# A change to a kernel

A Trainium2 kernel in raw Bass. Each change is traced through the code before it is run; then its result is given, and at the end why.

## The inputs

From the reference program:

~~~python
kernel_name = 'mk_gnn_preln_d2_gnn_r64_76b543'
~~~

The reference program's inputs, by name, type and shape:

~~~text
x: float32 [50000, 256]
src: int32 [12500]
dst: int32 [12500]
edge_attr_16: float32 [12500, 16]
edge_attr_4: float32 [12500, 4]
L0_gnn_W: float32 [256, 256]
L0_gnn_b: float32 [256]
L1_gnn_W_up0: float32 [64, 64]
L1_gnn_W_up1: float32 [64, 64]
L1_gnn_M1: float32 [16, 64]
L1_gnn_M2: float32 [64, 64]
L1_gnn_M3: float32 [64, 64]
L1_gnn_M4: float32 [64, 256]
L1_gnn_W_lin0: float32 [64, 64]
L1_gnn_W_lin1: float32 [64, 64]
L1_gnn_Wsc0: float32 [64, 64]
L1_gnn_Wsc1: float32 [64, 64]
L1_gnn_Wc0: float32 [64, 5]
L1_gnn_Wc1: float32 [64, 4]
L1_gnn_WB0: float32 [64, 64]
L1_gnn_WB1: float32 [64, 64]
L1_gnn_gamma0: float32 [64]
L1_gnn_beta0: float32 [64]
L1_gnn_gamma1: float32 [64]
~~~

## The kernel

This version passes the check below. Parts that the changes do not touch are left out, as marked.

~~~python
# ... lines 1 to 3 stand in the diff
ALU = mybir.AluOpType
ACT = mybir.ActivationFunctionType
F32 = mybir.dt.float32
BF16 = mybir.dt.bfloat16
F16 = mybir.dt.float16
I32 = mybir.dt.int32
P = 128
N = 50000
E = 12500
D = 256
C = 64
R = 16
J = 4
NG = P * J
G = -(-N // NG)
TAIL = N - (G - 1) * NG
TAILP = TAIL // J
T = -(-E // P)
T += T % 2
S = T // 2
LASTP = E - (P - 1) * T
PAD = T - LASTP
ROW = D + 1
EDGES = P * T
EPS = 1e-5
INV3 = 3.0 ** -0.5
XS = 8
# ... lines 31 to 36 stand in the diff
    def at(self, d=0):
        return self.b * self.unroll + (self.u - d)
    def live(self, d=0):
        assert not self.looped or self.k >= d, "more steps have to come before the loop"
        return 0 <= self.k - d < self.n
    def slot(self, d, m):
        return (self.u - d) % m
    def even(self, d):
        return (self.u - d) % 2 == 0
    def half(self, d):
        return self.b * (self.unroll // 2) + (self.u - d) // 2
    def uses(self, d, m):
        return self.b * (self.unroll // m) + (self.u - d) // m + 1
def run(eng, n, skew, body, first=2, unroll=4):
    hi = n // unroll - (1 if n % unroll == 0 else 0)
    for s in range(first * unroll):
        body(Step(s // unroll, s % unroll, s, n, unroll))
    with eng.Fori(first, hi, 1) as b:
        for u in range(unroll):
            body(Step(b, u, first * unroll + u, n, unroll, looped=True))
    for s in range(hi * unroll, n + skew):
        body(Step(s // unroll, s % unroll, s, n, unroll))
def run_written_out(n, skew, body):
    for s in range(n + skew):
        body(Step(s // 4, s % 4, s, n, 4))
def run_groups(eng, skew, body):
    run(eng, G, skew, body, first=1, unroll=XS)
class Signal:
    def __init__(self, sem, base=0):
        self.sem, self.base = sem, base
def done(eng, sem, s, d=0, per=1):
    if s.live(d):
        eng.wait_ge(sem.sem, s.at(d) * per + (per + sem.base))
def landed(eng, slots, s, d=0, dmas=1):
    if s.live(d):
        one = slots[s.slot(d, len(slots))]
        eng.wait_ge(one.sem, s.uses(d, len(slots)) * (16 * dmas) + one.base)
def all_landed(eng, slots, n, dmas=1):
    for i, one in enumerate(slots):
        eng.wait_ge(one.sem, 16 * dmas * len(range(i, n, len(slots))) + one.base)
def reused(slots, n, count):
    return [Signal(one.sem, one.base + 16 * len(range(i, n, len(slots)))) for i, one in enumerate(slots)][:count]
class Chain:
    def __init__(self, eng, sem, per=0, i=0, marked=0):
        self.eng, self.sem, self.base, self.per, self.k = eng, sem.sem, i * per + sem.base, per, marked
    def mark(self, instruction):
        self.k += 1
        instruction.then_inc(self.sem, 1)
    def wait(self):
        self.eng.wait_ge(self.sem, self.base + self.k)
    def __call__(self, instruction):
        self.mark(instruction)
        self.wait()
    def end(self):
        assert self.k == self.per, self.k
def build(nc, x, src, dst, ea16, ea4, W, b, Wup0, Wup1, M1, M2, M3, M4, Wlin0, Wlin1, Wsc0, Wsc1,
          Wc0, Wc1, WB0, WB1, gamma0, beta0, gamma1, out):
    with ExitStack() as ctx:
        def sb(name, shape, dt=F32):
            return ctx.enter_context(nc.sbuf_tensor(name, shape, dt))
        def sem(name):
            return ctx.enter_context(nc.semaphore(name))
        def sems(name, n):
            return [Signal(sem(f"{name}{i}")) for i in range(n)]
        def named(prefix, names):
            return {n: Signal(sem(f"{prefix}_{n}")) for n in names.split()}
        def after(signals, names):
            return {n: Signal(signals[n].sem, signals[n].base + S) for n in names.split()}
        def dram(name, shape, dt=F32):
            return nc.dram_tensor(name, shape, dt, kind="Internal").ap()
        x1_tab = dram("x1_tab", [N + 3 * P, D])
        msg_tab = dram("msg_tab", [EDGES + 2 * P, D])
# ... lines 109 to 119 stand in the diff
        iota_h = sb("iota_h", [P, G * J], F16)
        trash_i = sb("trash_i", [P, 2, 2], I32)
# ... lines 122 to 208 stand in the diff
        slot_sum = sb("slot_sum", [P, 5 * C])
        fin = sb("fin", [P, 8, C])
        scale = sb("scale", [P, 4, C])
        bias = sb("bias", [P, C])
        bank = [ctx.enter_context(nc.psum_tensor(f"bank{i}", [P, 512], F32)) for i in range(8)]
# ... lines 214 to 221 stand in the diff
            return rows.rearrange("p (c x) -> p x c", x=3)
        def groups(table):
            return (table[0:(G - 1) * NG, :].rearrange("(g p j) d -> g p (j d)", p=P, j=J),
# ... lines 225 to 227 left out
        def group(table, s, d=0):
# ... lines 229 to 231 left out
        def rows_of(index):
            return bass.IndirectOffsetOnAxis(ap=index, axis=0)
# ... lines 234 to 239 left out
        for to, e, w in ((ea16_sb, ea16, R), (ea4_sb[:].rearrange("p t r -> p (t r)"), ea4, 4)):
# ... lines 241 to 246 left out
        for to, w0, w1 in ((up_w, Wup0, Wup1), (lin_w, Wlin0, Wlin1), (sc_w, Wsc0, Wsc1)):
# ... lines 248 to 260 left out
        pre = named("pre", "dve_chain consts edges mlp inputs prepared b3 list_cleared cleared deg root dinv dinv_out has_dst "
                           "in_column in_column_sb rank place list_in")
        cnt = named("cnt", "rbf onehot counted turned0 act0 layer1 act1 layer2 act2 layer3 act3 layer4 weights")
        tpw_out = sems("tpw_out", 2)
        p1 = named("p1", "chain_a chain_b chain_m chain_n stats1 root1 norm1 relu1 turned ht xw x1 stats2 root2 norm2 "
                         "relu2 gram")
        x_in, x1_out, list_out, node_in = sems("x_in", XS), sems("x1_out", 2), sems("list_out", 1), sems("node_in", 1)
        e1 = named("e1", "own others chain_a chain_b chain_c eq sidx coef stats root norm relu turned ht xw v "
                         "merged add")
        e1_got, e1_out = sems("e1_got", 4), sems("e1_out", 1)
        odd = {n: Signal(p1[n].sem, S * per) for n, per in (("chain_m", 1), ("chain_n", 2), ("stats2", 1), ("root2", 1),
                                                            ("norm2", 1), ("relu2", 1), ("gram", 1))}
        e2 = named("e2", "chain_d differences chain_m weighted up gram message")
        e2 |= after(e1, "own others eq sidx stats root norm relu turned ht merged add")
# ... lines 275 to 288 stand in the diff
                e3[chain] = Signal(e1[chain].sem, 2 * S * per)
        n_consts = []
        waited = {nc.gpsimd.engine: sem("waited_pool"), nc.tensor.engine: sem("waited_pe"),
                  nc.vector.engine: sem("waited_dve")}
        def settle(eng):
            eng.sem_inc(waited[eng.engine], 1)
# ... lines 295 to 299 left out
        def _(pool):
            g = nc.gpsimd
            n = [0]
            def const(instruction, wait=False):
                n[0] += 1
                instruction.then_inc(pre["consts"].sem, 1)
                if wait:
                    pool.wait_ge(pre["consts"].sem, n[0])
            const(g.memset(ident[:], 0.0), wait=True)
# ... lines 309 to 312 left out
            const(g.memset(later[:, 1, P:2 * P], 1.0), wait=True)
# ... lines 314 to 319 left out
            const(g.memset(node_ok[:], 1.0), wait=True)
# ... lines 321 to 329 left out
            for i, end in enumerate((N, EDGES)):
                const(g.iota(trash_i[:, i, :], pattern=[[P, 2]], base=end, channel_multiplier=1))
            const(g.iota(no_node[:], pattern=[[0, T]], base=N + 2 * P, channel_multiplier=0))
# ... lines 333 to 339 stand in the diff
            const(g.memset(eps_col[:], EPS))
            n_consts.append(n[0])
            def rbf_step(s):
                if s.live():
# ... lines 344 to 348 left out
                    g.tensor_copy(rbf[:, s.slot(0, 2), :, 0:R],
                                  ea16_sb[:, bass.ds(s.at() * (2 * R), 2 * R)].rearrange("p (a r) -> p a r", a=2)
                                  ).then_inc(cnt["rbf"].sem, 1)
            run(pool, S, 0, rbf_step)
            def pace(n):
                if n % 3 == 0 and n // 3 > 3:
                    pool.wait_ge(p1["x1"].sem, 2 * (n // 3 - 3))
# ... lines 356 to 362 left out
            pool.wait_ge(p1["x1"].sem, 2)
# ... lines 364 to 401 left out
            pool.wait_ge(p1["x1"].sem, 2 * (G - 4))
            run_written_out(S, 4, e1_step)
            all_landed(pool, e1_out, S, dmas=2)
            def e2_step(s):
# ... lines 406 to 408 left out
                if s.k == S:
                    pool.wait_ge(e3["relu"].sem, e3["relu"].base)
                    all_landed(pool, e2_got, S, dmas=2)
                    pool.wait_ge(pre["list_in"].sem, 16)
# ... lines 413 to 418 left out
            pool.wait_ge(pre["cleared"].sem, CLEARED)
            run_written_out(S, 5, e2_step)
            def e3_step(s):
# ... lines 422 to 445 stand in the diff
        def _(sp):
            for to, what in edge_loads:
                sp.dma_start(to, what).then_inc(pre["edges"].sem, 16)
            sp.wait_ge(pre["consts"].sem, n_consts[1])
            for to, what in loads:
                sp.dma_start(to, what).then_inc(pre["inputs"].sem, 16)
            sp.dma_start(list_tab.rearrange("(p a) d -> p (a d)", p=P), no_node[:]).then_inc(pre["list_cleared"].sem, 16)
            sp.dma_start(x1_tab[N + 2 * P:N + 3 * P, :], zeros[:, 0:D]).then_inc(pre["cleared"].sem, 16)
            for table, end in ((msg_tab, EDGES), (x1_tab, N)):
                sp.dma_start(table[end:end + 2 * P, :].rearrange("(p a) d -> p (a d)", p=P),
                             zeros[:, 0:2 * D]).then_inc(pre["cleared"].sem, 16)
            m = msg_tab[0:EDGES, :].rearrange("(p t) d -> p (t d)", t=T)
            def tpw_step(s):
# ... lines 459 to 462 left out
                if s.live():
                    n = 2 * D
                    sp.dma_start(m[:, bass.ds(s.at() * n, n)], zeros[:, 0:n]).then_inc(pre["cleared"].sem, 16)
            run(sp, S, 4, tpw_step)
            def p1_step(s):
                if s.live():
                    done(sp, p1["x1"], s, XS, per=2)
                    rows, n = group(x_groups, s)
                    sp.dma_start(big[0:n, s.slot(0, XS), 0:J * D], rows).then_inc(x_in[s.slot(0, XS)].sem, 16)
                if s.live(4):
                    done(sp, p1["x1"], s, 4, per=2)
                    rows, n = group(x1_groups, s, 4)
# ... lines 475 to 484 left out
            sp.wait_ge(p1["x1"].sem, 2 * G)
# ... lines 486 to 488 left out
            sp.dma_start(idx3[:, 0, :], list_tab.rearrange("(p t) d -> p (t d)", p=P)).then_inc(pre["list_in"].sem, 16)
# ... lines 490 to 498 left out
            def e3_step(s):
                if s.live():
                    done(sp, e3["m_turned"], s, 4)
                    sp.dma_start(msg_in[:, s.slot(0, 4)].rearrange("p a d -> p (a d)"),
                                 msg_rows[:, bass.ds(s.at() * (2 * D), 2 * D)]
                                 ).then_inc(msg_got[s.slot(0, 4)].sem, 16)
                    landed(sp, e3_got, s, 0, dmas=2)
                    sp.dma_start(edge_x[s.at()], xg[:, s.slot(0, 4)].rearrange("p a d -> p (a d)")
                                 ).then_inc(ex_out[s.slot(0, 4)].sem, 16)
# ... lines 508 to 517 stand in the diff
                    all_landed(sp, ex_out, S)
                if s.k < 4:
                    return
                if s.k == 4:
                    for name in ("relu", "m_turned"):
                        sp.wait_ge(e3[name].sem, e3[name].base + S)
                if s.live():
# ... lines 525 to 548 stand in the diff
            mm = nc.tensor.matmul
            layers = ((cnt["turned0"], bank[2]), (cnt["layer1"], bank[3]), (cnt["layer2"], bank[6]),
                      (cnt["layer3"], bank[7]))
# ... lines 552 to 584 left out
            pe.wait_ge(pre["b3"].sem, 1)
            done(pe, cnt["weights"], Step(0, S - 1, S - 1, S, 4))
            mm(bank[4][:, 0:2 * P], zeros[:, 0:P], zeros[:, 0:2 * P], start=True, stop=False)
            pe.wait_ge(pre["has_dst"].sem, 1)
# ... lines 589 to 596 left out
            last.then_inc(pre["rank"].sem, 1)
# ... lines 598 to 612 left out
                        pe.wait_ge(sm["ht"].sem, s.at(3) * 2 + q + 1)
# ... lines 614 to 617 left out
                    last.then_inc(sm["turned"].sem, 1)
# ... lines 619 to 628 left out
                            pe.wait_ge(p1["x1"].sem, s.at(3) * 2 + q + 1)
                        pe.wait_ge(p1["ht"].sem, s.at(2) * 2 + q + 1)
# ... lines 631 to 685 left out
            def e2_step(s):
# ... lines 687 to 697 left out
                if s.live(2):
# ... lines 699 to 708 left out
                    for i in range(2):
                        h, w = h2[:, s.slot(2, 2), i, :], hw[:, s.slot(2, 2), i, :]
                        add_product(gram0, i, w[:, 0:C], h[:, 0:C + 1])
                        for c in range(1, 4):
# ... lines 713 to 718 stand in the diff
                if s.live(2):
                    landed(pe, msg_got, s, 2)
                    done(pe, e3["mt"], s, 3)
                    turn(msg_in[:, s.slot(2, 4)], bank[1], e3["m_turned"])
                if s.live(2):
                    done(pe, e3["relu"], s, 2)
                    done(pe, e3["ht"], s, 3)
# ... lines 726 to 736 stand in the diff
                    done(pe, e3["b"], s, 4)
                    for k in range(4):
                        for a in range(2):
# ... lines 740 to 759 left out
            mm(bank[7][:, 0:2 * SUMS], zeros[:, 0:P], zeros[:, 0:2 * SUMS], start=False, stop=True
               ).then_inc(fs["grams_end"].sem, 1)
            pe.wait_ge(fs["grams"].sem, 1)
            for i in range(2):
                mm(bank[i][0:C, 0:C], g_sb[:, i, 1 - i:1 - i + C], sc_twice[:, i, :], start=True,
                   stop=True).then_inc(fs["products"].sem, 1)
            pe.wait_ge(fs["z"].sem, 1)
            mm(bank[2][:, 0:2 * C], ones[0:C, :], z_sb[0:C, 0:2].rearrange("p a c -> p (a c)"), start=True, stop=True)
# ... lines 768 to 773 stand in the diff
                if s.live(3):
                    for q in range(2):
# ... lines 776 to 786 stand in the diff
        def _(act):
            s_act = nc.scalar.activation
            act.wait_ge(pre["consts"].sem, n_consts[0])
            for to, what in mlp_loads:
                act.dma_start(to, what).then_inc(pre["mlp"].sem, 16)
            def count_step(s):
                if s.live():
                    done(act, cnt["turned0"], s, 0)
                    done(act, cnt["layer1"], s, 1)
                    nc.scalar.copy(mlp_t[:, 0, :], bank[2][:, 0:P]).then_inc(cnt["act0"].sem, 1)
                for i, from_ in ((1, bank[3]), (2, bank[6]), (3, bank[7])):
                    if s.live(i):
                        done(act, cnt[f"layer{i}"], s, i)
                        done(act, cnt[f"layer{i + 1}"], s, i + 1)
                        s_act(mlp_t[:, i, :], from_[:, 0:P], ACT.Silu).then_inc(cnt[f"act{i}"].sem, 1)
# ... lines 802 to 807 left out
                    last.then_inc(cnt["weights"].sem, 1)
            run(act, S, 4, count_step)
            act.wait_ge(pre["consts"].sem, n_consts[1])
            act.wait_ge(pre["deg"].sem, 1)
            s_act(deg[:], deg[:], ACT.Sqrt).then_inc(pre["root"].sem, 1)
# ... lines 813 to 815 left out
            def root(sm, which, k, a, n, s, d=0):
# ... lines 817 to 819 left out
            def relu_group(a, j, row):
                return s_act(h2b[:, a, j, 1:ROW], row, ACT.Relu, bias=rs[:, 1, a, 2, j:j + 1],
                             scale=rs[:, 1, a, 1, j:j + 1])
            def root_group(a):
                s_act(sd[:, 1, a, 0:J], mv[:, 1, a, 0:J, 1], ACT.Sqrt, bias=eps_col[:]).then_inc(p1["root2"].sem, 1)
            def p1_step(s):
                def relu1(j):
                    a = s.slot(1, 2)
                    return s_act(hb[:, a, j, :], xj(big, s.slot(1, XS), D)[:, j, :], ACT.Relu,
                                 bias=rs[:, 0, a, 1, j:j + 1], scale=rs[:, 0, a, 0, j:j + 1])
# ... lines 830 to 833 left out
                        act.wait_ge(p1["turned"].sem, s.at(2) * 2 + q + 1)
                        if s.live(3):
                            act.wait_ge(p1["xw"].sem, s.at(3) * 2 + q + 1)
                        nc.scalar.copy(ht[:, q, :], bank[q][:]).then_inc(p1["ht"].sem, 1)
# ... lines 838 to 866 left out
                               ).then_inc(sm["add"].sem, 1)
            def e1_step(s):
                if s.live(3):
# ... lines 870 to 873 left out
                    for i in range(2):
                        last = s_act(vb[:, a, i, :], bank[2][:, i * D:(i + 1) * D], ACT.Identity,
                                     scale=coef[:, s.slot(3, 4), i:i + 1])
# ... lines 877 to 880 left out
                    nc.scalar.copy(ht[:, 0, :], bank[0][:]).then_inc(e1["ht"].sem, 1)
# ... lines 882 to 887 left out
                if s.live(1):
# ... lines 889 to 891 left out
                    for i in range(2):
                        last = s_act(hg[:, a, i, :], xg[:, s.slot(1, 4), i, 0:D], ACT.Relu,
                                     bias=rs[:, 0, a, 1, i:i + 1], scale=rs[:, 0, a, 0, i:i + 1])
                    last.then_inc(e1["relu"].sem, 1)
# ... lines 896 to 907 left out
            def e2_step(s):
# ... lines 909 to 911 left out
                    nc.scalar.copy(ht[:, 0, :], bank[0][:]).then_inc(e2["ht"].sem, 1)
# ... lines 913 to 918 left out
                    last.then_inc(e2["relu"].sem, 1)
                if s.live():
                    root(e2, "", 0, s.slot(0, 2), 2, s)
                if s.live(1):
# ... lines 923 to 926 left out
                    for i in range(2):
                        last = s_act(difference[:, i, :], spread[s.slot(1, 2)][:, 0:2 * P], ACT.Square,
                                     bias=own[:, s.slot(1, 2), 2 + i:3 + i])
                    last.then_inc(e2["differences"].sem, 1)
                if s.live(1):
                    done(act, e2["relu"], s, 1)
                    for i in range(2):
                        last = s_act(hw[:, a, i, :], h2[:, a, i, 1:ROW], ACT.Identity,
                                     scale=node_edge[:, bass.ds(s.at(1) * 2 + i, 1), 1, 1])
# ... lines 936 to 938 left out
                          ).then_inc(e2["eq"].sem, 1)
# ... lines 940 to 942 left out
            def e3_step(s):
# ... lines 944 to 952 left out
                if s.live(2):
                    done(act, e3["m_turned"], s, 2)
                    done(act, e3["a_done"], s, 3)
                    nc.scalar.copy(mt, bank[1][:]).then_inc(e3["mt"].sem, 1)
                if s.live(2):
                    done(act, e3["turned"], s, 2)
                    done(act, e3["o_done"], s, 6)
                    nc.scalar.copy(ht[:, s.slot(2, 4), :], bank[0][:]).then_inc(e3["ht"].sem, 1)
                if s.live(5):
# ... lines 962 to 971 stand in the diff
                    done(act, e3["norm"], s, 1)
                    done(act, e3["turned"], s, 3)
                    for i in range(2):
                        last = relu_row(h2[:, a, i, 1:ROW], xg[:, s.slot(1, 4), i, :], rs[:, 0, a], i)
                    last.then_inc(e3["relu"].sem, 1)
# ... lines 977 to 979 left out
            def p2_step(s):
                a = s.slot(1, 2)
                if s.k == 2:
                    for i in range(2):
                        act.wait_ge(fs["var"].sem, i + 1)
                        s_act(fin[:, 6 + i, :], fin[:, 4 + i, :], ACT.Sqrt, bias=eps_col[:]
                              ).then_inc(fs["root"].sem, 1)
                if s.live(1):
                    done(act, p2["norm"], s, 1)
                    done(act, p2["turned"], s, 3, per=2)
                for q in range(2):
                    if s.live(1):
                        relu_row(hb[:, a, q, :], xj(big, s.slot(1, XS), D)[:, q, :], rs[:, 0, a], q)
                    if s.live(2):
                        act.wait_ge(p2["turned"].sem, s.at(2) * 2 + q + 1)
                        if s.live(4):
                            act.wait_ge(p2["y"].sem, s.at(4) * 2 + q + 1)
                        nc.scalar.copy(ht[:, 2 * s.slot(2, 2) + q, :], bank[q][:]).then_inc(p2["ht"].sem, 1)
                if s.live():
                    root(p2, "", 0, s.slot(0, 2), J, s)
                if s.live(1):
                    for j in range(2, J):
                        last = relu_row(hb[:, a, j, :], xj(big, s.slot(1, XS), D)[:, j, :], rs[:, 0, a], j)
                    last.then_inc(p2["relu"].sem, 1)
            run_groups(act, 2, p2_step)
        @block.vector
        def _(dve):
# ... lines 1007 to 1035 left out
            def three_parts(chain, f, bf, to):
                chain(v.tensor_copy(bf[:, 0, :], f[:, 0, :]))
                chain(v.tensor_tensor(f[:, 1, :], f[:, 0, :], bf[:, 0, :], ALU.subtract))
                chain(v.tensor_copy(bf[:, 1, :], f[:, 1, :]))
                chain(v.tensor_tensor(f[:, 2, :], f[:, 1, :], bf[:, 1, :], ALU.subtract))
                chain(v.tensor_copy(bf[:, 2, :], f[:, 2, :]))
                chain(v.tensor_scalar(to, bf[:, 0, :], ident[0:3, 0:1], None, ALU.mult))
                chain(v.scalar_tensor_tensor(out=to, in0=bf[:, 1, :], scalar=ident[0:3, 1:2], in1=to,
                                             op0=ALU.mult, op1=ALU.add))
                return v.scalar_tensor_tensor(out=to, in0=bf[:, 2, :], scalar=ident[0:3, 2:3], in1=to,
                                              op0=ALU.mult, op1=ALU.add)
# ... lines 1047 to 1065 left out
            v.tensor_copy(b3[0:3, D:2 * D], b3[0:3, 0:D]).then_inc(pre["b3"].sem, 1)
            dve.wait_ge(cnt["counted"].sem, S)
            ends, starts = bank[0][:, 0:G * J], bank[1][:, 0:G * J]
            v.tensor_scalar(has_dst[:], ends, 0.0, None, ALU.is_gt).then_inc(pre["has_dst"].sem, 1)
            v.tensor_scalar(deg[:], ends, 1.0, None, ALU.add).then_inc(pre["deg"].sem, 1)
# ... lines 1071 to 1080 left out
            dve.wait_ge(pre["root"].sem, 1)
            link(v.reciprocal(dinv, deg[:]))
            dve.wait_ge(pre["rank"].sem, 1)
# ... lines 1084 to 1114 left out
            def p1_step(s):
# ... lines 1116 to 1152 left out
                if s.live(2):
                    for q in range(2):
                        dve.wait_ge(p1["xw"].sem, s.at(2) * 2 + q + 1)
                        for i in range(2):
                            j = 2 * q + i
                            y, row = bank[2 + q][:, i * D:(i + 1) * D], xj(big, s.slot(2, XS), D)[:, j, :]
# ... lines 1159 to 1165 left out
                        last.then_inc(p1["x1"].sem, 1)
                if s.live():
                    norm = one_over(p1, s.slot(0, 2), J, s, 0)
# ... lines 1169 to 1184 left out
                last.then_inc(sm["eq"].sem, 1)
# ... lines 1186 to 1220 left out
            def e1_step(s):
# ... lines 1222 to 1232 left out
                if s.live(1):
                    norm = one_over(e1, s.slot(1, 2), 2, s, 1)
# ... lines 1235 to 1248 left out
                if s.live():
                    sums = edge_moments(e1, e1_got, s, 2)
# ... lines 1251 to 1261 left out
            def e2_step(s):
# ... lines 1263 to 1265 left out
                if s.live(1):
                    norm = one_over(e2, s.slot(1, 2), 2, s, 1)
# ... lines 1268 to 1279 left out
                if s.live():
                    sums = edge_moments(e2, e2_got, s, 2)
# ... lines 1282 to 1298 left out
                if message:
                    one.wait()
# ... lines 1301 to 1304 left out
                if message:
                    one.wait()
# ... lines 1307 to 1311 left out
                    v.tensor_tensor(m[:, :, 1:4, :], m[:, :, 1:4, :], outer[:], ALU.add)
                    one.wait()
                    v.scalar_tensor_tensor(out=m[:, :, 0, :], in0=tmp_b[:], scalar=INV3, in1=m[:, :, 0, :],
# ... lines 1315 to 1320 stand in the diff
                if s.live():
                    sums = edge_moments(e3, e3_got, s, 2)
                if s.live(1):
# ... lines 1324 to 1326 left out
                if s.live(3):
# ... lines 1328 to 1332 left out
                    t0, t1, vv, scaled = term[:, a, 0, :], term[:, a, 1, :], vvs[:, a, :], scaleds[:, a, :]
# ... lines 1334 to 1349 left out
            def statistics():
                one = Chain(dve, fs["chain"])
                dve.wait_ge(fs["grams_end"].sem, 1)
                dve.wait_ge(e3["summed"].sem, S)
                v.tensor_copy(g_sb[:, 0, :], gram0[:, 0:C + 1])
                v.tensor_copy(row_sb[:], bank[7][:, 0:5 * C])
                v.tensor_copy(g_sb[:, 1, 0:C], gram1[:, 0:C]).then_inc(fs["grams"].sem, 1)
                dve.wait_ge(fs["grams"].sem, 1)
                dve.wait_ge(fs["products"].sem, 2)
# ... lines 1359 to 1361 left out
                dve.wait_ge(fs["sums"].sem, 1)
# ... lines 1363 to 1373 left out
                v.tensor_tensor(fin[:, 4, :], fin[:, 1, :], fin[:, 4, :], ALU.subtract).then_inc(fs["var"].sem, 2)
                dve.wait_ge(fs["root"].sem, 2)
                one(v.reciprocal(fin[:, 6:8, :], fin[:, 6:8, :]))
                v.tensor_tensor(scale[:, 0, :], fin[:, 6, :], g_b[:, 0, :], ALU.mult)
                for k in range(1, 4):
                    last = v.tensor_tensor(scale[:, k, :], fin[:, 7, :], g_b[:, 2, :], ALU.mult)
                one(last)
                one(v.tensor_tensor(bias[:], fin[:, 0, :], scale[:, 0, :], ALU.mult))
# ... lines 1382 to 1387 stand in the diff
                    statistics()
                if s.live():
                    landed(dve, y_in, s)
                    sums = moments(p2, "chain_a", 0, [xj(big, s.slot(0, XS), D)[:, j, :] for j in range(J)], s)
                    mean_variance(p2, sums, "stats", 0, s.slot(0, 2), J)
                o, x1 = xj(x1b, s.slot(3, 2), D), xj(big, s.slot(3, XS), D)
                def add_scalars(q):
                    dve.wait_ge(p2["y"].sem, s.at(3) * 2 + q + 1)
                    y = bank[2 + q][:].rearrange("p (j d) -> p j d", j=2)
                    v.tensor_tensor(o[:, 2 * q:2 * q + 2, 0:C], y[:, :, 0:C], x1[:, 2 * q:2 * q + 2, 0:C], ALU.add)
                def add_vectors(q):
                    y = bank[2 + q][:].rearrange("p (j d) -> p j d", j=2)
                    v.tensor_tensor(o[:, 2 * q:2 * q + 2, C:D].rearrange("p j (c x) -> p j c x", x=3),
                                    y[:, :, C:D].rearrange("p j (x c) -> p j c x", x=3),
                                    x1[:, 2 * q:2 * q + 2, C:D].rearrange("p j (x c) -> p j c x", x=3), ALU.add
# ... lines 1403 to 1409 stand in the diff
                if s.live(3):
                    add_vectors(0)
                if s.live():
                    minus_mean(p2, norm, s.slot(0, 2), J)
                if s.live(3):
# ... lines 1415 to 1440 stand in the diff
        "L1_gnn_gamma1"]
def kernel(**inputs):
    import numpy as _np
# ... lines 1444 to 1456 left out
~~~

## The check

Each version is built for the chip and then run in the instruction-level simulator with its race detector on. The run must end, and the outputs must be finite and agree with the reference within bounds. A version can fail by a data race, a semaphore race, a deadlock, NaN or inf, wrong values, a read of memory that it has not written, or a refusal by the build. The simulator fills memory that was never written with NaN and refuses most reads of bytes that still belong to an earlier tile.

## Change 1, to the kernel above

~~~diff
--- before.py
+++ after.py
@@ -1,3 +1,4 @@
+import math
 from contextlib import ExitStack
 import concourse.bass as bass
 from concourse import mybir
@@ -31,6 +32,7 @@
 NOWHERE = 1 << 20
 SUMS = 5 * C // 2
 assert TAIL == TAILP * J and 0 < LASTP < T
+assert NG == 1 << 9 and (N + 2 * P) // NG >= G
 class Step:
     def __init__(self, b, u, k, n, unroll, looped=False):
         self.b, self.u, self.k, self.n, self.unroll, self.looped = b, u, k, n, unroll, looped
@@ -109,11 +111,20 @@
         list_tab = dram("list_tab", [EDGES, 1], I32)
         node_tab = dram("node_tab", [G * NG, 3])
         tpw_tab = dram("tpw_tab", [S, P, 2 * D])
-        edge_o = dram("edge_o", [S, P, 2 * D])
         edge_x = dram("edge_x", [S, P, 2 * D])
         x1_odd = dram("x1_odd", [S, P, J * D])
+        o_rows = sb("o_rows", [P, S, 2, D])
+        o_flat = o_rows[:].rearrange("p s a d -> p (s a d)")
+        cut = [0]
+        def under(shape):
+            n = math.prod(shape[1:])
+            part = o_flat[0:shape[0], cut[0]:cut[0] + n]
+            cut[0] += n
+            assert cut[0] <= S * 2 * D
+            names = "abcd"[:len(shape) - 1]
+            return part.rearrange(f"p ({' '.join(names)}) -> p {' '.join(names)}", **dict(zip(names, shape[1:])))
         ident = sb("ident", [P, P])
-        later = sb("later", [P, 2, 2 * P])
+        later = under([P, 2, 2 * P])
         ones = sb("ones", [P, P])
         ones_bf = sb("ones_bf", [P, P], BF16)
         eps_col = sb("eps_col", [P, 1])
@@ -122,87 +133,97 @@
         trash = sb("trash", [P, 2, 2])
         no_node = sb("no_node", [P, T], I32)
         rank_i = sb("rank_i", [P, T], I32)
-        rank = sb("rank", [P, T])
+        rank = under([P, T])
         rank_hi = sb("rank_hi", [P, G * J], I32)
-        has_dst = sb("has_dst", [P, G * J])
-        columns_later = sb("columns_later", [G, J, G * J])
+        has_dst = under([P, G * J])
+        columns_later = under([G, J, G * J])
         in_column = sb("in_column", [G, J])
         valid = sb("valid", [P, T])
         vm1 = sb("vm1", [P, T])
-        node_ok = sb("node_ok", [P, G * J])
+        node_ok = under([P, G * J])
         zeros = sb("zeros", [P, 2 * D])
-        w_sb = sb("w_sb", [P, 2, D])
-        b_f = sb("b_f", [3, 3, D])
+        w_sb = under([P, 2, D])
+        b_f = under([3, 3, D])
         b_bf = sb("b_bf", [3, 3, D], BF16)
         b3 = sb("b3", [P, 2 * D], BF16)
-        up_w = sb("up_w", [P, 2, P])
+        up_w = under([P, 2, P])
         lin_w = sb("lin_w", [P, 2, P])
         sc_w = sb("sc_w", [P, 2, P])
         wb_w = sb("wb_w", [P, 2, P])
         fin_w = sb("fin_w", [P, 2, P])
-        m_sb = sb("m_sb", [P, 3, P])
-        m4_sb = sb("m4_sb", [P, 4 * C])
+        m_sb = under([P, 3, P])
+        m4_sb = under([P, 4 * C])
         sc_twice = sb("sc_twice", [P, 2, C])
         cw = sb("cw", [P, 9])
         g_b = sb("g_b", [P, 3, C])
         idx3 = sb("idx3", [P, 3, T], I32)
-        src_c = sb("src_c", [P, T])
-        dst_c = sb("dst_c", [P, T])
-        src_f = sb("src_f", [P, T])
-        dst_f = sb("dst_f", [P, T])
-        src_delta = sb("src_delta", [P, T])
-        rank_delta = sb("rank_delta", [P, T])
+        src_c = under([P, T])
+        dst_c = under([P, T])
+        src_f = under([P, T])
+        dst_f = under([P, T])
+        src_delta = under([P, T])
+        rank_delta = under([P, T])
         int_a = sb("int_a", [P, T], I32)
         int_b = sb("int_b", [P, T], I32)
         lo_d, hi_d, lo_s, hi_s = (sb(n, [P, T]) for n in ("lo_d", "hi_d", "lo_s", "hi_s"))
-        last_in_pair = sb("last_in_pair", [P, T])
-        node_edge = sb("node_edge", [P, T, 2, 3])
-        ea16_sb = sb("ea16_sb", [P, T * R])
-        ea4_sb = sb("ea4_sb", [P, T, 4])
-        deg = sb("deg", [P, G * J])
-        of_node = sb("of_node", [P, G * J, 3])
-        dinv2 = sb("dinv2", [P, G * J])
-        alone = sb("alone", [P, G * J])
-        no_dst = sb("no_dst", [P, G * J])
+        last_in_pair = under([P, T])
+        node_edge = under([P, T, 2, 3])
+        ea16_sb = under([P, T * R])
+        ea4_sb = under([P, T, 4])
+        deg = under([P, G * J])
+        of_node = under([P, G * J, 3])
+        dinv2 = under([P, G * J])
+        alone = under([P, G * J])
+        no_dst = under([P, G * J])
         onehot = sb("onehot", [P, 2, 2, 2, P + G * J], BF16)
-        rbf = sb("rbf", [P, 2, 2, C])
-        mlp_t = sb("mlp_t", [P, 4, P])
-        tpb = sb("tpb", [P, 2, 2, 4, C])
+        rbf = under([P, 2, 2, C])
+        mlp_t = under([P, 4, P])
+        tpb = under([P, 2, 2, 4, C])
         big = sb("big", [P, XS, J * D])
         hb = sb("hb", [P, 2, J, D])
         ht = sb("ht", [P, 4, 4 * P])
         x1b = sb("x1b", [P, 2, J * D])
-        h2b = sb("h2b", [P, 2, J, ROW])
+        h2b = under([P, 2, J, ROW])
         st = sb("st", [P, 2, J, 6])
         mv = sb("mv", [P, 2, 2, J, 2])
         sd = sb("sd", [P, 2, 2, J])
         rs = sb("rs", [P, 2, 2, 3, J])
         xg, msg_in = (big[:, i:i + 2, :].rearrange("p b (h a d) -> p (b h) a d", h=2, a=2) for i in (4, 6))
-        hg = sb("hg", [P, 2, 2, D])
+        hg = under([P, 2, 2, D])
         h2 = sb("h2", [P, 2, 2, ROW])
-        hw = sb("hw", [P, 2, 2, D])
-        vb = sb("vb", [P, 2, 2, D])
+        hw = under([P, 2, 2, D])
+        vb = under([P, 2, 2, D])
         own = sb("own", [P, 2, 4])
         sidx_f = sb("sidx_f", [P, 2])
         sidx = sb("sidx", [P, 4, 2], I32)
-        eq = sb("eq", [P, 4, 2, 2 * P])
+        eq = under([P, 4, 2, 2 * P])
         difference = x1b[:, 0, 0:4 * P].rearrange("p (a e) -> p a e", a=2)
-        eq_junk = sb("eq_junk", [P, 2, 2 * P])
+        eq_junk = under([P, 2, 2 * P])
         n_later = sb("n_later", [P, 2])
         coef = sb("coef", [P, 4, 2])
-        addb = sb("addb", [P, 4, 2, D])
-        dot = sb("dot", [P, 2, C])
-        products = sb("products", [P, 2, 3, C])
-        outer = sb("outer", [P, 2, 3, C])
-        tmp_a = sb("tmp_a", [P, 2, C])
-        tmp_b = sb("tmp_b", [P, 2, C])
+        addb = under([P, 4, 2, D])
+        dot = under([P, 2, C])
+        products = under([P, 2, 3, C])
+        outer = under([P, 2, 3, C])
+        tmp_a = under([P, 2, C])
+        tmp_b = under([P, 2, C])
         mt = hb[:, 0, 0:2, :].rearrange("p j d -> p (j d)")
         asq = x1b[:, :, 2 * D:4 * D].rearrange("p s (k e) -> p s k e", k=4)
-        vvs = sb("vvs", [P, 2, P])
-        scaleds = sb("scaleds", [P, 2, P])
-        term = sb("term", [P, 2, 2, P])
-        bsb = sb("bsb", [P, 2, 4, P])
-        osb = sb("osb", [P, 2, 2, 2 * D])
+        f_x = sb("f_x", [P, 4, 2, D])
+        poly = f_x[:].rearrange("p s a d -> p (s a d)")
+        vvs = poly[:, 0:D].rearrange("p (s e) -> p s e", s=2)
+        scaleds = poly[:, D:2 * D].rearrange("p (s e) -> p s e", s=2)
+        term = poly[:, 2 * D:4 * D].rearrange("p (s i e) -> p s i e", s=2, i=2)
+        bsb = poly[:, 4 * D:8 * D].rearrange("p (s k e) -> p s k e", s=2, k=4)
+        squares = sb("squares", [P, 2, 2, D])
+        group_of = sb("group_of", [P, 3, T])
+        group_i = sb("group_i", [P, T], I32)
+        last_group = sb("last_group", [P, S])
+        last_of_step = sb("last_of_step", [S, 2])
+        stores_first = sb("stores_first", [1, S], I32)
+        bias_f = sb("bias_f", [3, 3, C])
+        bias_bf = sb("bias_bf", [3, 3, C], BF16)
+        bias3 = sb("bias3", [P, 2, P], BF16)
         g_sb = sb("g_sb", [P, 2, C + 1])
         z_sb = sb("z_sb", [P, 3, C])
         row_sb = sb("row_sb", [P, 5 * C])
@@ -214,8 +235,6 @@
         gram0, gram1 = bank[4][:, 0:P], bank[4][:, P:2 * P]
         spread = (bank[6], bank[1])
         a_bank, o_bank = (bank[2], bank[3]), (bank[6], bank[5])
-        f_o, f_x = eq, addb
-        f_rows = [osb[:, a // 2, a % 2, :].rearrange("p (i d) -> p i d", i=2) for a in range(4)]
         def xj(t, slot, width):
             return t[:, slot, 0:J * width].rearrange("p (j d) -> p j d", j=J)
         def by_component(rows):
@@ -275,14 +294,15 @@
         e2_got, e2_out, tp_in = sems("e2_got", 4), sems("e2_out", 1), sems("tp_in", 2)
         e3 = named("e3", "chain_p m_turned mt a_done a b o_done o summed")
         e3 |= after(e2, "stats root norm relu turned ht")
-        e3_got, eo_out, ex_out, msg_got = sems("e3_got", 4), sems("eo_out", 2), sems("ex_out", 4), sems("msg_got", 4)
-        fs = named("fs", "chain grams grams_end products z sums var root weights")
-        p2 = named("p2", "biased chain_a chain_b stats root norm relu turned ht y out")
+        e3_got, ex_out, msg_got = sems("e3_got", 4), sems("ex_out", 4), sems("msg_got", 4)
+        fs = named("fs", "chain grams grams_end products z sums var root weights bias_chain bias3")
+        p2 = named("p2", "chain_a chain_b stats root norm relu turned ht y out")
         used = reused(x_in, G, XS)
         odd_in = used[:4]
         y_in, y_out = reused(odd_in, S, 4) + used[4:], sems("y_out", 2)
-        f = named("f", "chain rows")
-        f_in, f_out = reused(msg_got, S, 4), sems("f_out", 4)
+        f = named("f", "scaled rows stored")
+        f_in, f_out = reused(msg_got, S, 4), sems("f_out", 1)
+        thr = named("thr", "chain spread of_step row first")
         for chain, per in (("chain_a", 1), ("chain_b", 1), ("chain_c", 3)):
             e2[chain] = Signal(e1[chain].sem, S * per)
             if chain != "chain_c":
@@ -333,7 +353,7 @@
             for t in (m_sb, rbf):
                 const(g.memset(t[:], 0.0))
             n_consts.append(n[0])
-            for t in (up_w, lin_w, sc_w, wb_w, zeros, addb, b3):
+            for t in (up_w, lin_w, sc_w, wb_w, zeros, addb, b3, bias3):
                 const(g.memset(t[:], 0.0))
             for t in (ones[:], ones_bf[:], h2b[:, :, :, 0:1], h2[:, :, :, 0:1]):
                 const(g.memset(t, 1.0))
@@ -422,24 +442,29 @@
                 if s.live() and s.k >= 4:
                     gather(e3_got, s, 0, x1_tab, e3_free)
             run_written_out(S, 0, e3_step)
-            def p2_step(s):
-                if s.live(1):
-                    done(pool, p2["relu"], s, 1)
-                    settle(pool)
-                    x1 = xj(big, s.slot(1, XS), D)[:, :, 0:C]
-                    g.tensor_tensor(x1, x1, bias[:].unsqueeze(1).to_broadcast([P, J, C]), ALU.add
-                                    ).then_inc(p2["biased"].sem, 1)
             pool.wait_ge(fs["weights"].sem, 1)
-            run_groups(pool, 1, p2_step)
+            def rows_step(s):
+                one = Chain(pool, f["scaled"], 1, s.at())
+                landed(pool, f_in, s)
+                x1, o, scaled = f_x[:, s.slot(0, 4)], o_rows[:, s.k], squares[:, s.slot(0, 2)]
+                g.tensor_tensor(x1[:, :, 0:C], x1[:, :, 0:C], bias[:].unsqueeze(1).to_broadcast([P, 2, C]), ALU.add)
+                g.tensor_tensor(scaled[:, :, 0:C], o[:, :, 0:C], scale[:, 0, :].unsqueeze(1).to_broadcast([P, 2, C]),
+                                ALU.mult)
+                one(g.tensor_tensor(scaled[:, :, C:D].rearrange("p i (c x) -> p i c x", x=3),
+                                    o[:, :, C:D].rearrange("p i (x c) -> p i c x", x=3),
+                                    scale[:, 1, :].unsqueeze(1).unsqueeze(3).to_broadcast([P, 2, C, 3]), ALU.mult))
+                g.tensor_tensor(o, scaled, x1, ALU.add).then_inc(f["rows"].sem, 1)
+            run_written_out(S, 0, rows_step)
+            pool.wait_ge(f["rows"].sem, S)
+            pool.wait_ge(thr["first"].sem, 1)
             def f_step(s):
-                done(pool, f["rows"], s, 0)
-                if s.k == 0:
-                    all_landed(pool, y_out, G)
+                n = pool.value_load(stores_first[0:1, s.k:s.k + 1], min_val=1, max_val=G)
+                pool.wait_ge(f["stored"].sem, n)
                 for i in range(2):
                     t = 2 * s.k + i
-                    pool.indirect_dma_start(out, rows_of(idx3[:, 0, t:t + 1]), f_rows[s.slot(0, 4)][:, i, :],
+                    pool.indirect_dma_start(out, rows_of(idx3[:, 0, t:t + 1]), o_rows[:, s.k, i, :],
                                             None, bounds_check=N - 1, oob_is_err=False
-                                            ).then_inc(f_out[s.slot(0, 4)].sem, 16)
+                                            ).then_inc(f_out[0].sem, 16)
             run_written_out(S, 0, f_step)
             all_landed(pool, f_out, S, dmas=2)
         @block.sync
@@ -508,10 +533,6 @@
                 if s.k == S:
                     for k in range(4):
                         sp.dma_start(big[:, k, :], x1_groups[0][k]).then_inc(y_in[k].sem, 16)
-                if s.live(4):
-                    done(sp, e3["o"], s, 4)
-                    sp.dma_start(edge_o[s.at(4)].rearrange("p (a d) -> p a d", a=2),
-                                 osb[:, s.slot(4, 2), :, D:2 * D]).then_inc(eo_out[s.slot(4, 2)].sem, 16)
             run(sp, S, 4, e3_step)
             def p2_step(s):
                 if s.k == 0:
@@ -525,24 +546,23 @@
                     done(sp, p2["out"], s, XS, per=2)
                     rows, n = group(x1_groups, s)
                     sp.dma_start(big[0:n, s.slot(0, XS), :], rows).then_inc(y_in[s.slot(0, XS)].sem, 16)
-                if s.k == G:
-                    all_landed(sp, eo_out, S)
-                    for k in range(4):
-                        f_load(Step(0, k, k, S, 4))
+                if XS <= s.k < XS + S:
+                    f_load(Step((s.k - XS) // 4, (s.k - XS) % 4, s.k - XS, S, 4))
                 if s.live(6):
                     done(sp, p2["out"], s, 6, per=2)
                     rows, n = group(out_groups, s, 6)
                     sp.dma_start(rows, x1b[0:n, s.slot(6, 2), 0:J * D]).then_inc(y_out[s.slot(6, 2)].sem, 16)
+                if s.live(8):
+                    landed(sp, y_out, s, 8)
+                    sp.sem_inc(f["stored"].sem, 1)
             def f_load(s):
                 a = s.slot(0, 4)
+                if s.k == 0:
+                    sp.wait_ge(e3["summed"].sem, S)
                 done(sp, f["rows"], s, 4)
-                for to, table in ((f_o, edge_o), (f_x, edge_x)):
-                    sp.dma_start(to[:, a].rearrange("p a d -> p (a d)"), table[s.at()]).then_inc(f_in[a].sem, 16)
-            run_groups(sp, 6, p2_step)
-            def f_step(s):
-                if s.live() and s.k >= 4:
-                    f_load(s)
-            run(sp, S, 0, f_step)
+                sp.dma_start(f_x[:, a].rearrange("p a d -> p (a d)"), edge_x[s.at()]).then_inc(f_in[a].sem, 16)
+            for k in range(G + 8):
+                p2_step(Step(k // XS, k % XS, k, G, XS))
             all_landed(sp, y_out, G)
         @block.tensor
         def _(pe):
@@ -713,6 +733,11 @@
                             last = add_product(gram1, i + c, w[:, c * C:(c + 1) * C], h[:, 1 + c * C:1 + (c + 1) * C])
                     last.then_inc(e2["gram"].sem, 1)
             run(pe, S, 4, e2_step)
+            pe.wait_ge(thr["chain"].sem, 5)
+            mm(bank[5][0:S, 0:P], last_group[:], ident[:], start=True, stop=True).then_inc(thr["spread"].sem, 1)
+            pe.wait_ge(thr["of_step"].sem, 2)
+            mm(bank[5][0:1, 0:S], last_of_step[:, 1:2], ident[0:S, 0:S], start=True, stop=True
+               ).then_inc(thr["row"].sem, 1)
             pe.wait_ge(e2["add"].sem, e2["add"].base + S)
             mm(bank[7][:, 0:2 * SUMS], zeros[:, 0:P], zeros[:, 0:2 * SUMS], start=True, stop=False)
             def e3_step(s):
@@ -726,11 +751,15 @@
                     turn(h2[:, s.slot(2, 2), :, 1:ROW], bank[0], e3["turned"])
                 if s.live(6):
                     done(pe, e3["o"], s, 6)
-                    for h in range(2):
-                        for i in range(2):
-                            at, to = slice(h * SUMS, (h + 1) * SUMS), 64 * h + 32 * i
-                            last = mm(bank[7][to:to + 1, at], ones[:, 0:1],
-                                      osb[:, s.slot(6, 2), i, at], start=False, stop=False)
+                    for i in range(2):
+                        mm(bank[7][32 * i:32 * i + 1, 0:SUMS], ones[:, 0:1], squares[:, s.slot(6, 2), i, 0:SUMS],
+                           start=False, stop=False)
+                    for i in range(2):
+                        mm(bank[7][64 + 32 * i:65 + 32 * i, SUMS:D], ones[:, 0:1], squares[:, s.slot(6, 2), i, SUMS:D],
+                           start=False, stop=False)
+                    for i in range(2):
+                        o = o_flat[:, bass.ds(s.at(6) * (2 * D) + i * D, C)]
+                        last = mm(bank[7][64 + 32 * i:65 + 32 * i, D:D + C], ones[:, 0:1], o, start=False, stop=False)
                     last.then_inc(e3["summed"].sem, 1)
                 if s.live(2):
                     done(pe, e3["mt"], s, 2)
@@ -768,6 +797,7 @@
             mm(bank[2][:, 2 * C:3 * C], ones[:], z_sb[:, 2], start=True, stop=True)
             mm(bank[3][:, 0:5 * C], ones[:], row_sb[:], start=True, stop=True).then_inc(fs["sums"].sem, 1)
             pe.wait_ge(fs["weights"].sem, 1)
+            pe.wait_ge(fs["bias3"].sem, 1)
             def p2_step(s):
                 if s.live(2):
                     turn_group(p2, s)
@@ -776,11 +806,14 @@
                         if s.live(4):
                             pe.wait_ge(p2["out"].sem, s.at(4) * 2 + q + 1)
                         pe.wait_ge(p2["ht"].sem, s.at(3) * 2 + q + 1)
+                        mm(bank[2 + q][:].rearrange("p (j d) -> p j d", j=2)[:, :, 0:P], ones_bf[:],
+                           bias3[:].rearrange("p j d -> p (j d)"), start=True, stop=False)
                         for j in range(2):
                             for k in range(2):
                                 y = bank[2 + q][:, j * D + k * P:j * D + (k + 1) * P]
                                 at = slice((2 * j + k) * P, (2 * j + k + 1) * P)
-                                last = mm(y, ht[:, 2 * s.slot(3, 2) + q, at], fin_w[:, k, :], start=True, stop=True)
+                                last = mm(y, ht[:, 2 * s.slot(3, 2) + q, at], fin_w[:, k, :], start=False,
+                                          stop=(j == 1 and k == 1))
                         last.then_inc(p2["y"].sem, 1)
             run_groups(pe, 3, p2_step)
         @block.scalar
@@ -962,10 +995,10 @@
                     a = s.slot(5, 2)
                     done(act, e3["o_done"], s, 5)
                     done(act, e3["summed"], s, 7)
-                    landed(act, eo_out, s, 7)
                     o = o_bank[a][:].rearrange("p (k i c) -> p i k c", k=4, i=2)
-                    s_act(osb[:, a, :, 0:D].rearrange("p i (k c) -> p i k c", k=4), o, ACT.Square)
-                    nc.scalar.copy(osb[:, a, :, D:2 * D].rearrange("p i (k c) -> p i k c", k=4), o
+                    s_act(squares[:, a].rearrange("p i (k c) -> p i k c", k=4), o, ACT.Square)
+                    nc.scalar.copy(o_flat[:, bass.ds(s.at(5) * (2 * D), 2 * D)].rearrange("p (i k c) -> p i k c", i=2,
+                                                                                          k=4), o
                                    ).then_inc(e3["o"].sem, 1)
                 if s.live(1):
                     a = s.slot(1, 2)
@@ -1315,6 +1348,21 @@
                                            op0=ALU.mult, op1=ALU.add).then_inc(e2["message"].sem, 1)
                     one.end()
             run(dve, S, 3, e2_step)
+            dve.wait_ge(pre["list_in"].sem, 16)
+            one = Chain(dve, thr["chain"])
+            one(v.tensor_scalar(group_i[:], idx3[:, 0, :], 9, None, ALU.logical_shift_right))
+            one(v.tensor_copy(group_of[:, 0, :], group_i[:]))
+            v.tensor_scalar(group_of[:, 1, :], group_of[:, 0, :], 1.0, None, ALU.add)
+            one(v.tensor_scalar(group_of[:, 2, :], group_of[:, 0, :], float(G), None, ALU.is_lt))
+            one(v.tensor_tensor(group_of[:, 1, :], group_of[:, 1, :], group_of[:, 2, :], ALU.mult))
+            pairs = group_of[:, 1, :].rearrange("p (s a) -> p a s", a=2)
+            one(v.tensor_tensor(last_group[:], pairs[:, 0], pairs[:, 1], ALU.max))
+            of_step = Chain(dve, thr["of_step"])
+            dve.wait_ge(thr["spread"].sem, 1)
+            of_step(v.reduce_max(last_of_step[:, 0:1], bank[5][0:S, 0:P], axis=mybir.AxisListType.X))
+            of_step(v.tensor_scalar(last_of_step[:, 1:2], last_of_step[:, 0:1], 1.0, None, ALU.max))
+            dve.wait_ge(thr["row"].sem, 1)
+            v.tensor_copy(stores_first[:], bank[5][0:1, 0:S]).then_inc(thr["first"].sem, 1)
             def e3_step(s):
                 if s.live(1):
                     norm = one_over(e3, s.slot(1, 2), 2, s, 1)
@@ -1382,6 +1430,11 @@
                 v.tensor_tensor(fin_w[:].rearrange("p a c -> p (a c)"), sc_w[:].rearrange("p a c -> p (a c)"),
                                 scale[:].rearrange("p a c -> p (a c)"), ALU.mult)
                 v.tensor_tensor(bias[:], g_b[:, 1, :], bias[:], ALU.subtract).then_inc(fs["weights"].sem, 1)
+                dve.wait_ge(fs["weights"].sem, 1)
+                part = Chain(dve, fs["bias_chain"])
+                part(v.tensor_copy(bias_f[:, 0, :], bias[0:3, :]))
+                part(three_parts(part, bias_f, bias_bf, bias3[0:3, 0, 0:C]))
+                v.tensor_copy(bias3[0:3, 1, 0:C], bias3[0:3, 0, 0:C]).then_inc(fs["bias3"].sem, 1)
             dve.wait_ge(e3["relu"].sem, e3["relu"].base + S)
             def p2_step(s):
                 if s.k == 2:
@@ -1403,7 +1456,6 @@
                                     ).then_inc(p2["out"].sem, 1)
                 if s.live(3):
                     landed(dve, y_out, s, 5)
-                    done(dve, p2["biased"], s, 3)
                     add_scalars(0)
                 if s.live():
                     norm = one_over(p2, s.slot(0, 2), J, s, 0)
@@ -1415,26 +1467,6 @@
                     add_scalars(1)
                     add_vectors(1)
             run_groups(dve, 3, p2_step)
-            all_landed(dve, eo_out, S)
-            def f_step(s):
-                if s.live():
-                    a = s.slot(0, 4)
-                    one = Chain(dve, f["chain"], 2, s.at())
-                    landed(dve, f_in, s, 0, dmas=2)
-                    o, x1, result = f_o[:, a], f_x[:, a], f_rows[a]
-                    one.mark(v.tensor_tensor(o, o, scale[:].rearrange("p k c -> p (k c)").unsqueeze(1)
-                                             .to_broadcast([P, 2, D]), ALU.mult))
-                    landed(dve, f_out, s, 4, dmas=2)
-                    v.tensor_tensor(x1[:, :, 0:C], x1[:, :, 0:C], bias[:].unsqueeze(1).to_broadcast([P, 2, C]), ALU.add)
-                    one.wait()
-                    for i in range(2):
-                        last = v.tensor_tensor(result[:, i, C:D].rearrange("p (c x) -> p c x", x=3),
-                                               o[:, i, C:D].rearrange("p (x c) -> p c x", x=3),
-                                               x1[:, i, C:D].rearrange("p (x c) -> p c x", x=3), ALU.add)
-                    one(last)
-                    v.tensor_tensor(result[:, :, 0:C], o[:, :, 0:C], x1[:, :, 0:C], ALU.add).then_inc(f["rows"].sem, 1)
-                    one.end()
-            run(dve, S, 0, f_step)
 _INS = ["x", "src", "dst", "edge_attr_16", "edge_attr_4", "L0_gnn_W", "L0_gnn_b", "L1_gnn_W_up0", "L1_gnn_W_up1",
         "L1_gnn_M1", "L1_gnn_M2", "L1_gnn_M3", "L1_gnn_M4", "L1_gnn_W_lin0", "L1_gnn_W_lin1", "L1_gnn_Wsc0",
         "L1_gnn_Wsc1", "L1_gnn_Wc0", "L1_gnn_Wc1", "L1_gnn_WB0", "L1_gnn_WB1", "L1_gnn_gamma0", "L1_gnn_beta0",
~~~

### Trace

1. Hunks in diff order.
 - `import math`, and an assert on `NG`.
 - `edge_o` goes. `o_rows [P,S,2,D]` arrives and `under()` places old buffers in it.
 - About 45 `sb` become `under`. `osb` goes; `vvs`, `scaleds`, `term`, `bsb` move into `f_x`. New: `squares`, `group_*`, `last_*`, `stores_first`, `bias_*`.
 - `f_o`, `f_rows` go. Semaphores: `eo_out`, `biased` removed; `thr`, `f` (`scaled`, `stored`), `bias_chain`, `bias3` added.
 - Pool: `bias3` memset; `rows_step` replaces the bias step; `f_step` waits on a register value.
 - SP: no `edge_o` store; `f_load` moves into p2; `stored` increments.
 - PE: two `thr` matmuls in bank 5; sums read `squares` and `o_flat`; bias matmul in banks 2 and 3.
 - ACT: squares and raw copy go to the new buffers.
 - DVE: `thr` block, `bias3` parts; the whole old `f_step` removed.

2. Constants. G = ceil(50000/512) = 98, T = 98, S = 49, D = 256, C = 64, SUMS = 160. `o_rows` is 49·512 = 25088 elements per partition. Does `under` overflow it? Running sum: through `m4_sb` 5138; through `last_in_pair` 5824; `node_edge`, `ea16_sb`, `ea4_sb`, `deg` reach 8764; through `no_dst` 11116; through `tpb` 12908; `h2b` 14964; `hg`, `hw`, `vb` 18036; `eq`, `eq_junk` 20596; `addb` 22644; through `tmp_b` 23796. Below 25088, so the assert holds.

3. SBUF total in bytes per partition. `o_rows` 100352; small tables down to `lo_*` bring 119152; `onehot` 8320 gives 127472; `big` 160240; `hb`, `ht`, `x1b` 184816; statistics, `h2` and indices 189616; `f_x` 197808; `squares` 201904; group tensors 203872; bias tensors 205536; `g_sb` to `bias` 212712. 208 KiB is 212992. It fits by 280 bytes if tensors are packed without padding; raw allocator padding is not stated. A possible refusal, not a shown one.

4. Is old scratch still live when ACT writes `o_rows` in e3 step 5? That write follows `done(act, e3["o_done"], s, 5)`. PE reaches e3 after its e2 reads of `hw`, and DVE's e3 work follows its e2 messages. ACT is strict FIFO, so its `e3["ht"]` increment, which PE waits for before `o_done`, covers its own e2 work. The addb scatter must land before e3 reads `msg_tab`; that wait lies in left-out lines.

5. The `thr` counts. `one(...)` is called for shift, copy, is_lt, mult and max: five, matching `pe.wait_ge(thr["chain"].sem, 5)`. `of_step` is called twice, matching 2. An empty slot holds N+2P = 50256; 50256 >> 9 = 98, not below G, so it contributes 0, and the max with 1 keeps the value in 1..98. Shapes: `last_group` [128,49] against `ident` gives [49,128]; then [49,1] against `ident[0:49,0:49]` gives [1,49]. PE's e3 writes to bank 5 wait on `e3["b"]`, which DVE produces after its `stores_first` copy. Closed.

6. The `stored` counter. At SP step k the store of group k−6 is issued, then `landed(sp, y_out, s, 8)` waits for group k−8 on the same slot's semaphore. Could k−6 fill the count? At k = 10 that is group 4 against group 2. The store of 4 waits `p2["out"]`, and DVE wrote group 4 only after `landed(dve, y_out, s, 5)`, which is group 2. So group 2 had its full 16 before; the Trainium skill's DMA page warns that two DMAs in flight on one semaphore can fill each other's count, and they are not in flight together here. The last trip, k = 105, gives group 97 and `stored` 98.

7. Deadlock around `f_load`. At SP step 12, `done(sp, f["rows"], s, 4)` needs Pool row 0, which needs `fs["weights"]` from DVE's p2 step 2. Its input groups 0 to 3 are loaded at the end of e3, and nothing there needs SP step 12. Pool waits `stored` only after all rows. No cycle.

8. `f_x` aliases `vvs`, `term` and `bsb`. The first load follows `sp.wait_ge(e3["summed"].sem, S)`, which also orders the last PE read of `squares` before Pool writes `scaled` there. Reuse four steps on waits `f["rows"]`.

9. Sums: columns 0:160, 160:256 and raw 0:64 go to rows 32i and 64+32i, as the old 320-column split did. The bias matmul starts each bank once, clearing its bits over the bank (the Trainium skill's PSUM page); columns 128:256 of each half then overwrite, and the others add.

10. `rows_step` layouts. Is the component order of the three terms the same? The line for `scaled` writes `"p i (c x) -> p i c x"` and reads `o` through `"p i (x c) -> p i c x"`, so `scaled[:, :, C:D]` is channel-major: element C+1 holds channel 0, x = 1. The final line is `g.tensor_tensor(o, scaled, x1, ALU.add)` with `x1 = f_x[...]` taken flat.

11. In which order does `f_x` hold its rows? It is loaded flat from `edge_x[s.at()]`, which is stored flat from `xg`, gathered from `x1_tab`. The removed code read the same table as `x1[:, i, C:D].rearrange("p (x c) -> p c x", x=3)`, and p2's `add_vectors` still views `x1` rows as `"p j (x c) -> p j c x"`. So the table is component-major: element C+1 holds channel 1, x = 0.

12. Does any hunk reorder `edge_x` or `f_x`? The `edge_x` store is unchanged, the `f_x` load is a flat copy, and the only Pool write to `x1` before the add is the bias on 0:C. So columns 65 to 254 mostly add a residual from another channel and component. All 49 steps do this.

13. Do these rows reach the output? `f_step` sends `o_rows[:, s.k, i, :]` to `out` at `idx3[:, 0, t]`, after `stored` shows that group's own store landed. They replace the rows that p2 stored for every listed node. The scalar columns are right; the vector columns differ by the size of the residual itself.

14. Weighing: the permuted residual is certain on every schedule and stays finite. The 280-byte margin in step 3 could refuse the build first, but no printed line shows padding. Forecast: the kernel builds and runs to the end, and the output disagrees with the reference in the vector columns of listed nodes.

Verdict before the run: it gives wrong values (chance of passing: 4 in 100).

### Result

The version was refused by the build.

~~~text
AssertionError: ran out of SBUF while allocating tensor scale (dt.float32[128, 4, 64]); need 1024B, have 832B (base=228512, top=229344)
  line 1486, in kernel: build(nc, *args)
  line 232, in build: scale = sb("scale", [P, 4, C])
  line 98, in sb: return ctx.enter_context(nc.sbuf_tensor(name, shape, dt))
~~~

## Trying a fix

Step 3's margin fails: `scale` needs 1024B, `bias` then 256B, against 832B left, so 448B are missing. `group_of` takes 1176B only before e3 and fits `o_rows`' spare tail. Steps 10 to 12 name a second fault, the flat residual add, mended too.

~~~diff
--- before.py
+++ after.py
@@ -217,5 +217,5 @@
         bsb = poly[:, 4 * D:8 * D].rearrange("p (s k e) -> p s k e", s=2, k=4)
         squares = sb("squares", [P, 2, 2, D])
-        group_of = sb("group_of", [P, 3, T])
+        group_of = under([P, 3, T])
         group_i = sb("group_i", [P, T], I32)
         last_group = sb("last_group", [P, S])
@@ -454,5 +454,9 @@
                                     o[:, :, C:D].rearrange("p i (x c) -> p i c x", x=3),
                                     scale[:, 1, :].unsqueeze(1).unsqueeze(3).to_broadcast([P, 2, C, 3]), ALU.mult))
-                g.tensor_tensor(o, scaled, x1, ALU.add).then_inc(f["rows"].sem, 1)
+                g.tensor_tensor(o[:, :, 0:C], scaled[:, :, 0:C], x1[:, :, 0:C], ALU.add)
+                g.tensor_tensor(o[:, :, C:D].rearrange("p i (c x) -> p i c x", x=3),
+                                scaled[:, :, C:D].rearrange("p i (c x) -> p i c x", x=3),
+                                x1[:, :, C:D].rearrange("p i (x c) -> p i c x", x=3), ALU.add
+                                ).then_inc(f["rows"].sem, 1)
             run_written_out(S, 0, rows_step)
             pool.wait_ge(f["rows"].sem, S)
~~~

`scale` and `bias` need 1280B and find about 2008B. The cut grows from 23796 to 24090, below 25088. DVE finishes `group_of` before its e3 work, which ACT's first `o_rows` write follows through `b` and `o_done`. The split add matches channel and component order. The remaining risk is the lifetime of other buffers under `o_rows`, whose uses are partly left out, and the wait on a loaded register. Chance of passing: 77 in 100.

The patched version was refused by the build.

~~~text
AssertionError: matmul with a register-addressed operand needs every operand at partition 0; out starts at partition 64
  line 571, in build: @block.tensor
  line 791, in _: run(pe, S, 6, e3_step)
  line 58, in run: body(Step(b, u, first * unroll + u, n, unroll, looped=True))
  line 766, in e3_step: last = mm(bank[7][64 + 32 * i:65 + 32 * i, D:D + C], ones[:, 0:1], o, start=False, stop=False)
~~~

### A second try, on top of the first

The space fault is gone: allocation passes and the build reaches PE, where a fault that it hid now shows. The residual mend is not yet tested. In the looped part of `run(pe, S, 6, e3_step)`, `s.at(6)` holds a register, so `o_flat[:, bass.ds(...)]` is register-addressed. Such a matmul needs every operand at partition 0. For i = 0 the change's output starts at 64 + 32·0 = 64; i = 1 would start at 96. The `squares` matmuls use static slots. The raw sums need an output row 0. Columns D:D+C of row 0 are free: `squares` fills only 0:SUMS there, and the opening zero matmul covers all rows. The sum over partitions of `row_sb` through `ones` counts any row alike, so both i may accumulate there, with `run` kept.

~~~diff
--- before.py
+++ after.py
@@ -764,5 +764,5 @@
                     for i in range(2):
                         o = o_flat[:, bass.ds(s.at(6) * (2 * D) + i * D, C)]
-                        last = mm(bank[7][64 + 32 * i:65 + 32 * i, D:D + C], ones[:, 0:1], o, start=False, stop=False)
+                        last = mm(bank[7][0:1, D:D + C], ones[:, 0:1], o, start=False, stop=False)
                     last.then_inc(e3["summed"].sem, 1)
                 if s.live(2):
~~~

Output, `ones` and `o` now all start at partition 0, for both values of i. Row 0 takes 98 additions in columns 256 to 319 instead of 49 in each of two rows, a small change in rounding. The PE queue keeps their order, and the last matmul still raises `summed`. Risks left are a further hidden fault: buffer lifetimes under `o_rows`, the register wait in `f_step`, or bank 5's use in left-out lines. Chance of passing: 77 in 100.

The patched version passed the check.

The run confirms that the build now finds its space, accepts the raw sums and ends with agreeing outputs; the patched version was not run on a chip. The patch cures both refusals and gives up only the separate output rows of the two raw sums. No run tested the residual hunk alone, so the fault rests on the printed layouts, while the passing run covers the code with its mend. The first forecast's list of remaining risks left the matmul rule out.

## Why change 1 failed

Two rules of the build decide this case, each as its message reports it.

The first is the allocator's limit. The buffers taken out, or moved under `o_rows` or `f_x`, free 111568 bytes, while `o_rows` adds 100352 and the other new buffers 15920. Counted without padding, the change therefore needs 4704 bytes more than the version before it, and the message shows the space run out at `scale`.

The second is that a matmul with a register-addressed operand takes all its operands at partition 0. Before the change the sums read `osb[:, s.slot(6, 2), i, at]`. `slot` counts with the unroll position alone, so that address is a plain number even in the loop, and an output at row 64 was accepted. `o_rows` has one place per step instead of two slots, so its address has to come from the step number, which the loop holds in a register.

On a chip. The build refuses this version, so no program exists and nothing reaches a chip.

The trace in hindsight. Step 3's packed sum of 212712 is right, but it assumes packing for dozens of tensors, among them `eps_col` at 4 bytes, `in_column` at 16, `cw` at 36 and many `[P, T]` at 392. Rounding those before `scale` to 32 bytes would cost 568, twice the margin; that rounding is likely, not shown. The limit was also taken as exactly 208 KiB, which the Trainium skill's SBUF page gives only as approximate. A build refusal comes before any value, so step 14 should have ranked it first, and its forecast that the kernel builds is false.

Step 9 places the raw sums at rows 64+32i and compares them with the old split, but it does not ask how the new operand is addressed. That is where the second refusal lay. Step 1 miscounts: 40 buffers become `under`, not about 45.

Steps 10 to 13 name a third fault, channel-major `scaled` added to component-major `x1`. The printed code supports it, but no run showed its effect. The patched version does not have it.

To carry over. When a change adds a large SBUF buffer and the packed total comes within a few hundred bytes of the limit, round every tensor up to 32 bytes before calling it a fit, and rank a build refusal ahead of any fault in values. When a buffer goes from a few slots to one place per step, look at each matmul that reads it inside a hardware loop such as `Fori`: if its address comes from the step number, it now sits in a register, and every operand has to start at partition 0. In steps written out by Python the address stays a plain number.
